# A change to a kernel

A Trainium2 kernel in raw Bass. Each change is traced through the code before it is run; then its result is given, and at the end why.

## The inputs

The reference program's inputs, by name, type and shape:

~~~text
x: float32 [4, 512, 256]
ctx_1024: float32 [4, 512, 256]
L0_ffn_kernel: bfloat16 [256, 256]
L0_ffn_input_scale: float32 [1]
L0_ffn_kernel_scale: float32 [1]
L0_ffn_bias: bfloat16 [256]
L1_xattn_Wq: float32 [256, 256]
L1_xattn_Wkv: float32 [512, 256]
L1_xattn_Wproj: float32 [256, 256]
L1_xattn_bproj: float32 [256]
L1_ffn_router_weight: float32 [8, 256]
L1_ffn_router_bias: float32 [8]
L1_ffn_gate_up_proj: float32 [8, 1024, 256]
L1_ffn_gate_up_proj_bias: float32 [8, 1024]
L1_ffn_down_proj: float32 [8, 256, 512]
L1_ffn_down_proj_bias: float32 [8, 256]
~~~

## The kernel

This version passes the check below. Parts that the changes do not touch are left out, as marked.

~~~python
from contextlib import ExitStack
import concourse.bass as bass
import numpy as np
from concourse import mybir
F32, F16, BF16, I32 = mybir.dt.float32, mybir.dt.float16, mybir.dt.bfloat16, mybir.dt.int32
ALU, ACT, AX = mybir.AluOpType, mybir.ActivationFunctionType, mybir.AxisListType
P = 128
B, S, D = 4, 512, 256
H, HD = 16, 16
T = S // P
KD = D // P
NT = B * T
# ... lines 13 to 16 left out
HH = H // 2
# ... lines 18 to 45 left out
    for half in range(2):
# ... lines 47 to 54 left out
    out["before"] = np.tile((np.arange(E)[None, :] < np.arange(E)[:, None]).astype(np.float32)[None], (P, 1, 1))
# ... lines 56 to 69 left out
def phase_a(nc, t, stack0_d, stack1_d, max_d, x_d, xt_d):
    with ExitStack() as ctx:
        def sb(name, shape, dt=F32):
            return ctx.enter_context(nc.sbuf_tensor(name, shape, dt))
        def sem(name):
            return ctx.enter_context(nc.semaphore(name))
# ... lines 76 to 92 left out
        t0 = [[sb(f"t0_{w}{i}", [P, 2, S], F16) for i in range(2)] for w in "qk"]
        v0 = [sb(f"v0_{i}", [P, T, D], F16) for i in range(2)]
        state = sb("state", [P, T - 1, P])
# ... lines 96 to 118 left out
        misc = ctx.enter_context(nc.psum_tensor("misc", [P, 2, 512], F32))
        sc = ctx.enter_context(nc.psum_tensor("sc", [P, 2, 512], F32))
# ... lines 121 to 145 left out
        r_sc, r_mask, r_hi, r_lo = (sem(f"r_{n}") for n in ("sc", "mask", "hi", "lo"))
        r_out, r_add = sem("r_out"), sem("r_add")
        quant = sem("quant")
        xq_tr, xq_cp = sem("xq_tr"), sem("xq_cp")
        ffn_mm, ffn_y, ffn_b, ffn_x = (sem(f"ffn_{n}") for n in ("mm", "y", "b", "x"))
        tr3, t3_hi, t3_lo = sem("tr3"), sem("t3_hi"), sem("t3_lo")
        c3_hi, c3_lo = sem("c3_hi"), sem("c3_lo")
        qk_mm, qk_hi, qk_lo = sem("qk_mm"), sem("qk_hi"), sem("qk_lo")
        v_mm, v_hi, v_lo = sem("v_mm"), sem("v_hi"), sem("v_lo")
        st1_out = [sem(f"st1_out{i}") for i in range(2)]
        rows_in = sem("rows_in")
        st1_in = [sem(f"st1_in{i}") for i in range(2)]
        m_sc, m_max = sem("m_sc"), sem("m_max")
        m_16 = sem("m_16")
        m_tr, m_cp = sem("m_tr"), sem("m_cp")
        m_out = sem("m_out")
        m_in = [sem(f"m_in{i}") for i in range(2)]
        v_cp = sem("v_cp")
        x_mid = sem("x_mid")
        x_back = sem("x_back")
        s_mm, s_exp = sem("s_mm"), sem("s_exp")
        p_hi, p_lo = sem("p_hi"), sem("p_lo")
        pv_mm = sem("pv_mm")
        o_rec, o_mul = sem("o_rec"), sem("o_mul")
        o_tr, o_hi, o_lo = sem("o_tr"), sem("o_hi"), sem("o_lo")
        x_bias = sem("x_bias")
        pr_mm, pr_x = sem("pr_mm"), sem("pr_x")
        la_bn, la_mv, la_ve, la_rs, la_out = (sem(f"la_{n}") for n in ("bn", "mv", "ve", "rs", "out"))
        tr4, t4_hi, t4_lo = sem("tr4"), sem("t4_hi"), sem("t4_lo")
        x_out = sem("x_out")
        flat = lambda ap: ap.rearrange("p t d -> p (t d)")
        LAST = B - 1
        SLOTS = 2 * H
        def prep_plan(b):
            yield 0.0, ("stats", b, 0)
            yield 0.1, ("rotate_k", b, 0)
            yield 0.6, ("normalise", b, 0)
            yield 0.7, ("split_ctx", b, 0)
            yield 1.1, ("rotate", b, 0)
            for (half, w), turn, low in (((0, 0), 1.9, 2.4), ((0, 1), 2.1, 2.6), ((1, 0), 3.2, 3.6), ((1, 1), 3.3, 3.7)):
                yield turn, ("turn0", b, (half, w))
                yield low, ("turn0_low", b, (half, w))
            for half, time in ((0, 3.9), (1, 8.0)):
                yield time, ("state", b, half)
                yield time + 0.55, ("state_sum", b, half)
                yield time + 1.0, ("state_low", b, half)
# ... lines 192 to 203 stand in the diff
                yield time + 0.5, ("v_low", b, u)
            yield 11.8, ("stats", b, 1)
            yield 12.3, ("normalise", b, 1)
            for i in range(3):
                yield 12.6 + i / 2, ("quantise", b, i)
            yield 14.0, ("turn_q", b, 0)
            yield 14.6, ("copy_q", b, 0)
            yield 14.7, ("linear", b, 0)
            yield 15.3, ("linear_add", b, 0)
            yield 15.6, ("stats", b, 2)
            yield 16.1, ("normalise", b, 2)
            for k in range(KD):
                yield 16.3 + k / 10, ("turn3", b, k)
                yield 16.8 + k / 10, ("turn3_low", b, k)
            yield 17.9, ("stack1", b, 0)
            yield 17.9, ("next_inputs", b, 0)
        def maxima_plan(b, half, first, last, rows):
            n = 2 * HH
            for i in range(n):
                yield first + i * (last - first) / n, ("maxima", b, (half, i // 2, i % 2))
            yield rows, ("max_split", b, half)
            yield rows + 0.3, ("max_turn", b, half)
            yield rows + 0.8, ("max_copy", b, half)
        def out_plan(b):
            yield 0.0, ("x_back", b, 0)
            yield 1.8, ("x_bias", b, 0)
            yield 2.0, ("divide", b, 3)
            for k in range(KD):
                yield 2.65 + k / 20, ("o_turn", b, k)
                yield 3.1 + k / 20, ("o_low", b, k)
            for u, time in enumerate((3.8, 4.35)):
                yield time, ("o_proj", b, u)
                yield time + 0.5, ("o_add", b, u)
            yield 4.9, ("stats_a", b, 0)
            yield 5.4, ("normalise_a", b, 0)
            for k, time in enumerate((5.9, 6.5)):
                yield time, ("turn4", b, k)
                yield time + 0.45, ("turn4_low", b, k)
            yield 7.5, ("out_store", b, 0)
        def in_order(*plans):
            yield from (step for _, step in sorted((s for plan in plans for s in plan), key=lambda s: s[0]))
        MAX1, MAX0 = (1.3, 12.5, 12.6), (19.0, 28.2, 28.5)
        def batch_steps(b, before, more):
            def attention():
                yield -0.3, ("stack1", b, 1)
                yield -0.2, ("banks", b, 0)
# ... lines 250 to 255 stand in the diff
                        yield slot + 0.5, ("values", b - 1, (H - 1, g))
                yield 1.7, ("take_v", b, 0)
                for g in range(3):
                    yield 8 * g + 10.0, ("divide", b, g)
            plans = [attention(), maxima_plan(b, 1, *MAX1)]
            if more:
                plans += [prep_plan(b + 1), maxima_plan(b + 1, 0, *MAX0)]
            if before:
                plans.append(out_plan(b - 1))
            return in_order(*plans)
        def end_steps(b):
            for g in range(2):
                yield "values", b, (H - 1, g)
            yield from in_order(out_plan(b))
        def start_steps():
            return in_order(prep_plan(0), maxima_plan(0, 0, *MAX0))
        BANKS = {"turn0": ("misc", 1), "state": ("misc", 1), "r_outs": ("misc", 1), "turn_q": ("misc", 2),
                 "linear": ("misc", 2), "turn3": ("misc", 1), "qk": ("misc", 1), "v": ("misc", 1),
                 "o_turn": ("misc", 1), "o_proj": ("misc", 1), "turn4": ("misc", 1),
                 "r_scores": ("sc", 2), "maxima": ("sc", 2), "max_turn": ("sc", 1)}
        bank_no = {}
        def bank(name, arg, i=0):
            pair, n = bank_no[name, arg]
            return (misc if pair == "misc" else sc)[:, (n + i) % 2, :]
        def run(steps, engine, loop=True):
            used = {"misc": 0, "sc": 0}
            def emit(order):
                for name, b, arg in order:
                    if name in BANKS:
                        pair, n = BANKS[name]
                        bank_no[name, arg] = (pair, used[pair])
                        used[pair] += n
                    if name in steps:
                        steps[name](b, arg)
            emit(start_steps())
            emit(batch_steps(0, False, True))
            if loop:
                with engine.Fori(1, LAST) as i:
                    emit(batch_steps(i, True, True))
            else:
                for i in range(1, LAST):
                    emit(batch_steps(i, True, True))
            emit(batch_steps(LAST, True, False))
            emit(end_steps(LAST))
        block = ctx.enter_context(nc.Block())
        @block.sync
        def _(sp):
            n_const = [0]
            def const(dst, src):
                sp.dma_start(dst, src).then_inc(const_in, 16)
                n_const[0] += 1
            def load_x(b):
                sp.dma_start(x_p[:], t["x"].rearrange("(b t p) d -> b p t d", b=B, t=T)[b]).then_inc(x_in, 16)
            def load_ctx(b):
                for dst, name in ((ctx_n, "ctx"), (ctx_s, "ctx_swapped")):
                    sp.dma_start(dst[:], t[name].rearrange("(b t p) d -> b p t d", b=B, t=T)[b]).then_inc(ctx_in, 16)
                sp.dma_start(ctx_t[:], t["ctx_t"].rearrange("(k p) (b n) -> b p k n", k=KD, b=B)[b]).then_inc(ctx_in, 16)
            load_x(0)
            const(ident[:], t["ident"])
            const(w8_raw[:], t["L0_ffn_kernel"].rearrange("(k p) d -> p k d", k=KD))
            const(s_in[:], t["L0_ffn_input_scale"][None, :].to_broadcast([P, 1]))
            const(s_k[:], t["L0_ffn_kernel_scale"][None, :].to_broadcast([P, 1]))
            const(wq_raw, t["wq_t"].rearrange("(k p) d -> p k d", k=KD))
            const(wp_raw, t["wp_t"].rearrange("(k p) d -> p k d", k=KD))
            const(wkv_raw, t["wkv_t"].rearrange("(k p) d -> p k d", k=KD))
            const(q_cos[:], t["q_cos"])
            const(q_sin[:], t["q_sin"])
            const(k_cos[:], t["k_cos"])
            const(k_sin[:], t["k_sin"])
            const(causal[:], t["causal"])
            const(chunk_decay[:], t["chunk_decay"])
            const(bias0[:], t["L0_ffn_bias"][None, :].to_broadcast([P, D]))
            const(biasp[:], t["L1_xattn_bproj"][None, :].to_broadcast([P, D]))
            assert n_const[0] == N_CONST
            sp.wait_ge(zeros_ok, 4)
            for i in range(2):
# ... lines 332 to 339 left out
            def turn0_low(b, arg):
# ... lines 341 to 347 left out
                if (half, w) == (0, 1):
                    stack0(b, 0)
            def stack0(b, half):
# ... lines 351 to 356 left out
            def qk_low(b, n):
# ... lines 358 to 372 left out
            def max_copy(b, half):
# ... lines 374 to 383 left out
                    sp.wait_ge(v0_lo, b + 1)
                    sp.wait_ge(rot_k, (b + 1) * 2)
                    sp.wait_ge(c3_lo, b + 1)
                    sp.wait_ge(upd, (b + 1) * 2)
                    load_ctx(b + 1)
                    sp.wait_ge(ln_out, (b + 1) * 3)
                    sp.wait_ge(x_mid, (b + 1) * 16)
                    load_x(b + 1)
            def x_back_(b, _):
                sp.wait_ge(x_mid, (b + 1) * 16)
                need(sp, x_out, b * 3 * 16)
                sp.dma_start(x_a[:], x_d.rearrange("(b t) p d -> b p t d", b=B)[b]).then_inc(x_back, 16)
            def out_store(b, _):
                sp.wait_ge(pr_x, (b + 1) * 2)
                sp.dma_start(x_d.rearrange("(b t) p d -> b p t d", b=B)[b], x_a[:]).then_inc(x_out, 16)
                sp.wait_ge(t4_lo, (b + 1) * 2)
                for hl in range(2):
                    sp.dma_start(xt_d[hl][b], o_t[hl][:]).then_inc(x_out, 16)
            run({"turn0_low": turn0_low, "stack0": stack0, "qk_low": qk_low, "stack1": stack1, "max_copy": max_copy,
                 "next_inputs": next_inputs, "x_back": x_back_, "out_store": out_store}, sp, loop=False)
            sp.wait_ge(x_out, B * 3 * 16)
        @block.gpsimd
        def _(pool):
            pool.memset(half_power[:], -0.5).then_inc(const_ok, 1)
            for buf in (kz0[0], kz0[1], kz1[0], kz1[1]):
                pool.memset(buf[:], 0.0).then_inc(zeros_ok, 1)
            pool.wait_ge(const_in, N_CONST * 16)
            pool.wait_ge(const_ok, CONSTS)
            def root(ve_t, rs_t, s_ve, s_rs, n):
                pool.wait_ge(s_ve, n)
                pool.tensor_tensor(rs_t[:], ve_t[:], half_power[:], ALU.pow).then_inc(s_rs, 1)
            def stats(b, j):
                root(ve, rstd, ln_ve, ln_rs, b * 3 + j + 1)
            def rotate_k(b, _):
                pool.wait_ge(ctx_in, (b + 1) * 48)
                need(pool, tr0, b * 4)
                need(pool, upd, b * 2)
                pool.tensor_tensor(k_r[:], ctx_n[:], k_cos[:], ALU.mult)
                pool.tensor_tensor(ctx_s[:], ctx_s[:], k_sin[:], ALU.mult).then_inc(rot_k, 1)
                pool.wait_ge(rot_k, b * 2 + 1)
                pool.tensor_tensor(k_r[:], k_r[:], ctx_s[:], ALU.add).then_inc(rot_k, 1)
            def split_ctx(b, _):
                pool.wait_ge(v0_hi, b + 1)
# ... lines 427 to 447 stand in the diff
            act.wait_ge(const_in, N_CONST * 16)
            for hl, w_raw in ((wq, wq_raw), (wkv, wkv_raw), (wp, wp_raw)):
                act.activation(hl[0][:], w_raw, ACT.Copy, scale=WS).then_inc(w16_hi, 1)
            def split_ctx(b, _):
                act.wait_ge(ctx_in, (b + 1) * 48)
                need(act, r_out, b * 8)
                act.activation(v0[0][:], ctx_n[:], ACT.Copy).then_inc(v0_hi, 1)
                need(act, v_mm, b * 2)
                act.activation(c3[0][:], ctx_t[:], ACT.Copy).then_inc(c3_hi, 1)
            def turn0(b, arg):
                half, w = arg
                if half == 0:
                    need(act, st0_out[0], b * 4 * 16)
                    need(act, st0_out[1], b * 4 * 16)
                    need(act, r_out, b * 8)
                act.wait_ge(tr0, b * 4 + 2 * half + w + 1)
                act.activation(t0[w][0][:, half, :], bank("turn0", arg), ACT.Copy).then_inc(t0_hi, 1)
            def state_low(b, half):
# ... lines 466 to 472 stand in the diff
                    act.wait_ge(r_mask, b * 16 + n + 1)
                    need(act, r_out, b * 8 + half * 4 + c - 1)
                    act.activation(rs[0][:, c % 2, 4 * g:4 * g + 4, :], rm[:, n % 2], ACT.Copy).then_inc(r_hi, 1)
            def turn3(b, k):
                act.wait_ge(tr3, b * 2 + k + 1)
                need(act, qk_mm, b * 4)
                act.activation(x3[0][:, k, :], bank("turn3", k), ACT.Copy).then_inc(t3_hi, 1)
            def qk(b, n):
                act.wait_ge(qk_mm, b * 4 + n + 1)
                need(act, st1_out[n % 2], (b * 4 + 2 * (n // 2)) * 16)
                act.activation(t1[0][:, n % 2, :], bank("qk", n), ACT.Copy, scale=1 / WS).then_inc(qk_hi, 1)
            def v(b, u):
                act.wait_ge(v_mm, b * 2 + u + 1)
                need(act, v_cp, b * 2)
                act.activation(v_next[0][:, 2 * u:2 * u + 2, :, 0:HD],
                               bank("v", u).rearrange("p (t h d) -> p t h d", t=2, h=H),
                               ACT.Copy, scale=1 / WS).then_inc(v_hi, 1)
            def score(b, arg):
                h, g = arg
                for kt in range(2 * g, 2 * g + 2):
                    act.wait_ge(s_mm, b * 64 + h * 4 + kt + 1)
                    if kt % 2 == 0:
                        need(act, p_lo, b * 32 + 2 * h + g - 1)
                    act.activation(p32[:, g, kt % 2, :], st[:, kt % 2, :], ACT.Exp, scale=QSCALE).then_inc(s_exp, 1)
                act.wait_ge(s_exp, b * 64 + h * 4 + 2 * g + 2)
                need(act, pv_mm, b * 16 + h - 1)
                act.activation(ph[:, h % 2, 2 * g:2 * g + 2, :], p32[:, g], ACT.Copy).then_inc(p_hi, 1)
            def o_turn(b, k):
                act.wait_ge(x_back, (b + 1) * 16)
                act.wait_ge(o_tr, b * 2 + k + 1)
                act.activation(o_t[0][:, k, :], bank("o_turn", k), ACT.Copy).then_inc(o_hi, 1)
            def turn4(b, k):
# ... lines 505 to 511 stand in the diff
            def steps(sem_):
                count = [0]
                def done(ins):
                    count[0] += 1
                    ins.then_inc(sem_, 1)
                    dve.wait_ge(sem_, count[0])
                return done, count
            def to_e4m3(v, m, dst, done):
                done(dve.tensor_scalar(m.bitcast(I32), v.bitcast(I32), 0x7F800000, None, ALU.bitwise_and))
                done(dve.tensor_scalar(m, m, 2.0 ** -6, 1.5 * 2.0 ** 20, ALU.max, ALU.mult))
                done(dve.tensor_tensor(v, v, m, ALU.add))
                done(dve.tensor_tensor(v, v, m, ALU.subtract))
                done(dve.tensor_scalar(m, v, 1.1 * 2.0 ** 119, 0.0, ALU.mult, ALU.mult))
                return dve.tensor_tensor(dst, v, m, ALU.add)
            dve.wait_ge(const_in, N_CONST * 16)
            dve.tensor_copy(ident16[:], ident[:]).then_inc(const_ok, 1)
            dve.tensor_copy(ident_bf[:], ident[:]).then_inc(const_ok, 1)
            dve.memset(v_next[0][:, :, :, HD:HD + 1], 1.0).then_inc(const_ok, 1)
            dve.memset(v_next[1][:, :, :, HD:HD + 1], 0.0).then_inc(const_ok, 1)
            done, count = steps(w8_step)
            dve.reciprocal(r_in[:], s_in[:])
            dve.tensor_tensor(s_both[:], s_in[:], s_k[:], ALU.mult)
            done(dve.reciprocal(r_k[:], s_k[:]))
            done(dve.tensor_scalar(w8a, w8_raw[:].rearrange("p k d -> p (k d)"), r_k[:, 0:1], None, ALU.mult))
            done(to_e4m3(w8a, w8b, w8[:].rearrange("p k d -> p (k d)"), done))
            assert count[0] == W8_STEPS
            for n, (hl, w_raw) in enumerate(((wq, wq_raw), (wkv, wkv_raw), (wp, wp_raw))):
                dve.wait_ge(w16_hi, n + 1)
                dve.scalar_tensor_tensor(hl[1][:], w_raw, WS, hl[0][:], ALU.mult, ALU.subtract).then_inc(w16_lo, 1)
            dve.wait_ge(w16_lo, 3)
            def variance(x, bn6_, mv_, ve_, s_bn, s_mv, s_ve, n):
                for i in range(T):
                    ins = dve.bn_stats(bn6_[:, i, :], x[:, i, :])
                ins.then_inc(s_bn, 1)
                dve.wait_ge(s_bn, n)
                mean, diff, dev, sq = (mv_[:, i, :] for i in range(4))
                k = (n - 1) * 3
                dve.tensor_tensor(mean, bn6_[:, :, 1], bn6_[:, :, 4], ALU.add)
                dve.tensor_tensor(diff, bn6_[:, :, 1], bn6_[:, :, 4], ALU.subtract)
                dve.tensor_tensor(dev, bn6_[:, :, 2], bn6_[:, :, 5], ALU.add).then_inc(s_mv, 1)
                dve.wait_ge(s_mv, k + 1)
                dve.tensor_tensor(sq, diff, diff, ALU.mult)
# ... lines 554 to 564 left out
            def stats(b, j):
                if j == 0:
                    dve.wait_ge(x_in, (b + 1) * 16)
                    need(dve, ln_out, b * 3)
                if j == 1:
                    dve.wait_ge(r_add, (b + 1) * 8)
                if j == 2:
                    dve.wait_ge(ffn_x, (b + 1) * 2)
                variance(x_p, bn6, mv, ve, ln_bn, ln_mv, ln_ve, b * 3 + j + 1)
            def normalise(b, j):
                if j == 0:
                    need(dve, tr3, b * 2)
                if j == 2:
                    dve.wait_ge(rot_q, (b + 1) * 2)
                    need(dve, tr4, (b - 1) * 2)
                centre(x_p, x_b if j == 1 else x_n, mv, rstd, ln_rs, ln_out, b * 3 + j + 1)
            def rotate(b, _):
                dve.wait_ge(ln_out, b * 3 + 1)
                need(dve, tr0, b * 4)
                need(dve, quant, b * QUANT_STEPS)
                two = lambda a: a[:].rearrange("p t (i two) -> p (t i) two", two=2)
                dve.tensor_tensor(q_r[:], x_n[:], q_cos[:], ALU.mult)
                for i in range(2):
                    ins = dve.tensor_tensor(two(q_s)[:, :, i], two(x_n)[:, :, 1 - i], two(q_sin)[:, :, i], ALU.mult)
                ins.then_inc(rot_q, 1)
                dve.wait_ge(rot_q, b * 2 + 1)
                dve.tensor_tensor(q_r[:], q_r[:], q_s[:], ALU.add).then_inc(rot_q, 1)
            def turn0_low(b, arg):
                half, w = arg
                dve.wait_ge(t0_hi, b * 4 + 2 * half + w + 1)
                dve.tensor_tensor(t0[w][1][:, half, :], bank("turn0", arg), t0[w][0][:, half, :],
                                  ALU.subtract).then_inc(t0_lo, 1)
            def state_sum(b, half):
                n = (b * 2 + half) * 5
                dve.wait_ge(upd, b * 2 + half + 1)
                need(dve, state_hi, b * 2 + half)
                need(dve, state_lo, b * 2 + half)
                u = bank("state", half).rearrange("p (c n) -> p c n", c=T)
                dve.tensor_tensor(state[:, 0], u[:, 0], chunk_decay[:, half], ALU.mult).then_inc(state_ok, 1)
                for c in range(1, T - 1):
                    dve.wait_ge(state_ok, n + 2 * c - 1)
                    dve.tensor_tensor(state[:, c], u[:, c], state[:, c - 1], ALU.add).then_inc(state_ok, 1)
                    dve.wait_ge(state_ok, n + 2 * c)
                    dve.tensor_tensor(state[:, c], state[:, c], chunk_decay[:, half], ALU.mult).then_inc(state_ok, 1)
# ... lines 609 to 615 stand in the diff
                    dve.wait_ge(r_sc, b * 16 + n + 1)
                    need(dve, r_hi, b * 16 + n - 1)
                    need(dve, r_lo, b * 16 + n - 1)
                    dve.tensor_tensor(rm[:, n % 2], bank("r_scores", arg, g).rearrange("p (h n) -> p h n", h=4),
                                      causal[:, None, :].to_broadcast([P, 4, P]), ALU.mult).then_inc(r_mask, 1)
            def r_add_(b, arg):
                half, c = arg
                dve.wait_ge(r_out, b * 8 + half * 4 + c + 1)
                xs = x_p[:, c, half * P:(half + 1) * P]
                dve.tensor_tensor(xs, bank("r_outs", arg)[:, 0:P], xs, ALU.add).then_inc(r_add, 1)
            def quantise(b, i):
                count = [(0, 3, 5)[i]]
                def done(ins):
                    count[0] += 1
                    ins.then_inc(quant, 1)
                    dve.wait_ge(quant, b * QUANT_STEPS + count[0])
                v, m = flat(qa[:]), flat(qb[:])
                if i == 0:
                    dve.wait_ge(ln_out, b * 3 + 2)
                    dve.wait_ge(tr0, (b + 1) * 4)
                    done(dve.tensor_scalar(v, flat(x_b[:]), r_in[:, 0:1], None, ALU.mult))
                    done(dve.tensor_scalar(m.bitcast(I32), v.bitcast(I32), 0x7F800000, None, ALU.bitwise_and))
                    done(dve.tensor_scalar(m, m, 2.0 ** -6, 1.5 * 2.0 ** 20, ALU.max, ALU.mult))
                if i == 1:
                    done(dve.tensor_tensor(v, v, m, ALU.add))
                    done(dve.tensor_tensor(v, v, m, ALU.subtract))
                if i == 2:
                    done(dve.tensor_scalar(m, v, 1.1 * 2.0 ** 119, 0.0, ALU.mult, ALU.mult))
                    need(dve, xq_tr, b * 2)
                    done(dve.tensor_tensor(flat(x_q[:]), v, m, ALU.add))
                    assert count[0] == QUANT_STEPS
            def copy_q(b, _):
                for k in range(KD):
                    dve.wait_ge(xq_tr, b * 2 + k + 1)
                    need(dve, ffn_mm, b * 2)
                    dve.tensor_copy(xq_t[:, k, :], bank("turn_q", 0, k)[:, 0:256].bitcast(BF16)).then_inc(xq_cp, 1)
            def linear_add(b, _):
                for u in range(2):
                    n = b * 2 + u + 1
                    dve.wait_ge(ffn_mm, n)
                    need(dve, ffn_b, n - 1)
                    dve.tensor_scalar(y_a[:].rearrange("p t d -> p (t d)"), bank("linear", 0, u),
                                      s_both[:, 0:1], None, ALU.mult).then_inc(ffn_y, 1)
# ... lines 659 to 665 left out
            def turn3_low(b, k):
                dve.wait_ge(t3_hi, b * 2 + k + 1)
                dve.tensor_tensor(x3[1][:, k, :], bank("turn3", k), x3[0][:, k, :], ALU.subtract).then_inc(t3_lo, 1)
            def qk_low(b, n):
                dve.wait_ge(qk_hi, b * 4 + n + 1)
                dve.scalar_tensor_tensor(t1[1][:, n % 2, :], bank("qk", n), 1 / WS, t1[0][:, n % 2, :],
                                         ALU.mult, ALU.subtract).then_inc(qk_lo, 1)
            def v_low(b, u):
# ... lines 674 to 677 left out
            def maxima(b, arg):
                half, h, g = arg
                for i in range(2):
# ... lines 681 to 684 left out
                    dve.tensor_reduce(neg_max[:, qt, h % 2, h // 2:h // 2 + 1], bank("maxima", arg, i), AX.X,
# ... lines 686 to 690 left out
                dve.wait_ge(m_16, b * 4 + half * 2 + 1)
                dve.tensor_tensor(max16[:, :, :, 1, :], neg_max[:], max16[:, :, :, 0, :],
                                  ALU.subtract).then_inc(m_16, 1)
            def max_copy(b, half):
                dve.wait_ge(m_tr, b * 2 + half + 1)
                need(dve, m_out, (b * 2 + half) * 16)
                dve.tensor_copy(max_t[:], bank("max_turn", half)[0:4 * HP, 0:256].bitcast(F16)).then_inc(m_cp, 1)
            def take_v(b, _):
                need(dve, pv_mm, b * 16)
                dve.wait_ge(v_lo, (b + 1) * 2)
                for hl in range(2):
                    dve.tensor_copy(v_cur[hl][:], v_next[hl][:]).then_inc(v_cp, 1)
            def divide(b, g):
                dve.wait_ge(pv_mm, b * 16 + 4 * g + 4)
                need(dve, o_mul, b * 4 + g)
                o = pv[:, g % 2, 0:4 * T * (HD + 1)].rearrange("p (h q d) -> p h q d", h=4, q=T)
                dve.reciprocal(rden[:], o[:, :, :, HD]).then_inc(o_rec, 1)
                if g == 0:
                    need(dve, o_tr, b * 2)
                dve.wait_ge(o_rec, b * 4 + g + 1)
                dst = o_n[:].rearrange("p q (g h d) -> p g h q d", g=4, h=4)[:, g]
                dve.tensor_tensor(dst, o[:, :, :, 0:HD], rden[:, :, :, None].to_broadcast([P, 4, T, HD]),
                                  ALU.mult).then_inc(o_mul, 1)
            def x_bias_(b, _):
                dve.wait_ge(x_back, (b + 1) * 16)
                dve.tensor_tensor(x_a[:], x_a[:], biasp[:, None, :].to_broadcast([P, T, D]), ALU.add).then_inc(x_bias, 1)
            def o_low(b, k):
                dve.wait_ge(o_hi, b * 2 + k + 1)
                dve.tensor_tensor(o_t[1][:, k, :], bank("o_turn", k), o_t[0][:, k, :], ALU.subtract).then_inc(o_lo, 1)
            def o_add(b, u):
                dve.wait_ge(x_bias, b + 1)
                dve.wait_ge(pr_mm, b * 2 + u + 1)
                xs = x_a[:, 2 * u:2 * u + 2, :].rearrange("p t d -> p (t d)")
                dve.scalar_tensor_tensor(xs, bank("o_proj", u), 1 / WS, xs, ALU.mult, ALU.add).then_inc(pr_x, 1)
            def stats_a(b, _):
                dve.wait_ge(pr_x, (b + 1) * 2)
                variance(x_a, bn6_a, mv_a, ve_a, la_bn, la_mv, la_ve, b + 1)
            def normalise_a(b, _):
                if not (isinstance(b, int) and b + 2 > LAST):
                    dve.wait_ge(rot_q, (b + 3) * 2)
                centre(x_a, x_n, mv_a, rstd_a, la_rs, la_out, b + 1)
            def turn4_low(b, k):
# ... lines 733 to 739 stand in the diff
                 "stats_a": stats_a, "normalise_a": normalise_a, "turn4_low": turn4_low}, dve)
        @block.tensor
        def _(pe):
            pe.wait_ge(const_ok, CONSTS)
            pe.wait_ge(w16_lo, 3)
            pe.wait_ge(w8_step, W8_STEPS)
            THREE = ((0, 0), (0, 1), (1, 0))
            read = {"misc": [None, None], "sc": [None, None]}
            def take(name, arg, read_by, i=0):
                last = read[bank_no[name, arg][0]]
                if last[0] is not None:
                    pe.wait_ge(*last[0])
                last[:] = [last[1], read_by]
                return bank(name, arg, i)
            def banks(b, _):
                read["misc"][:] = [(qk_lo, b * 4 + 3), (qk_lo, b * 4 + 4)]
                read["sc"][:] = [(m_max, b * 64 + 32), (m_cp, b * 2 + 1)]
            def turn(to, src, col):
                for i in range(T):
                    ins = pe.transpose(to[:, i * P:(i + 1) * P], src[:, i, col * P:(col + 1) * P], ident[:])
                return ins
            def turn0(b, arg):
                half, w = arg
                to = take("turn0", arg, (t0_lo, b * 4 + 2 * half + w + 1))
                pe.wait_ge(rot_q if w == 0 else rot_k, (b + 1) * 2)
                turn(to, q_r if w == 0 else k_r, half).then_inc(tr0, 1)
            def state_(b, half):
                to = take("state", half, (state_ok, (b * 2 + half) * 5 + 5))
                pe.wait_ge(rot_k, (b + 1) * 2)
                for c in range(T - 1):
                    cols = slice(half * P, (half + 1) * P)
                    ins = pe.matmul(to[:, c * P:(c + 1) * P], k_r[:, c, cols], ctx_n[:, c, cols],
                                    start=True, stop=True)
                ins.then_inc(upd, 1)
            def r_scores(b, arg):
                half, c = arg
                if c == 0:
                    pe.wait_ge(st0_in, (b * 2 + half + 1) * 12 * 16)
                tok = slice(c * P, (c + 1) * P)
                for g in range(2):
                    n = half * 8 + c * 2 + g
                    to = take("r_scores", arg, (r_mask, b * 16 + n + 1), g)
                    for i in range(4):
                        pair, par = 2 * g + i // 2, i % 2
                        ins = pe.matmul(to[:, i * P:(i + 1) * P], kz0[par][0:KR, pair, tok], sq0[0:KR, pair, tok],
                                        start=True, stop=True)
                    ins.then_inc(r_sc, 1)
            def r_outs(b, arg):
                half, c = arg
                tok = slice(c * P, (c + 1) * P)
                to = take("r_outs", arg, (r_add, b * 8 + half * 4 + c + 1))
                first = True
                if c:
                    pe.wait_ge(state_lo, b * 2 + half + 1)
                    for qi, si in THREE:
                        pe.matmul(to[:, 0:P], t0[0][qi][:, half, tok], state_s[si][:, c - 1, :],
                                  start=first, stop=False, skip_group_check=True)
                        first = False
                if c == 0 and half == 0:
                    pe.wait_ge(v0_lo, b + 1)
                for h in range(HH):
# ... lines 801 to 803 left out
                    for si, vi in THREE:
                        ins = pe.matmul(to[:, h * HD:(h + 1) * HD], rs[si][:, c % 2, h, :],
                                        v0[vi][:, c, col:col + HD], start=first, stop=True, skip_group_check=True)
                        first = False
                ins.then_inc(r_out, 1)
            def turn_q(b, _):
                pe.wait_ge(quant, (b + 1) * QUANT_STEPS)
                for k in range(KD):
                    to = take("turn_q", 0, (xq_cp, b * 2 + k + 1), k)
# ... lines 813 to 816 left out
            def linear(b, _):
                for u in range(2):
                    to = take("linear", 0, (ffn_y, b * 2 + u + 1), u)
# ... lines 820 to 826 left out
            def turn3(b, k):
                to = take("turn3", k, (t3_lo, b * 2 + k + 1))
                pe.wait_ge(ln_out, (b + 1) * 3)
                turn(to, x_n, k).then_inc(tr3, 1)
            def qk(b, n):
                w, m = 1 - n // 2, n % 2
                to = take("qk", n, (qk_lo, b * 4 + n + 1))
                pe.wait_ge(*((t3_lo, (b + 1) * 2) if w == 0 else (c3_lo, b + 1)))
                src, wt = (x3, wq) if w == 0 else (c3, wkv)
                for j, (wi, xi) in enumerate(THREE):
# ... lines 837 to 840 left out
            def v(b, u):
                to = take("v", u, (v_lo, b * 2 + u + 1))
                for i in range(2):
                    tok = slice((2 * u + i) * P, (2 * u + i + 1) * P)
                    for j, (xi, wi) in enumerate(THREE):
# ... lines 846 to 849 left out
            def maxima(b, arg):
# ... lines 851 to 853 left out
                for i in range(2):
                    qt = 2 * g + i
                    to = take("maxima", arg, (m_max, b * 64 + half * 32 + h * T + qt + 1), i)
                    pe.matmul(to, sq1[0:KR, half, h // 2, qt * P:(qt + 1) * P], kz1[h % 2][0:KR, half, h // 2, :],
                              start=True, stop=True).then_inc(m_sc, 1)
            def max_turn(b, half):
                to = take("max_turn", half, (m_cp, b * 2 + half + 1))
# ... lines 861 to 865 left out
            def score(b, arg):
                h, g = arg
                half, pair, par = h // HH, (h % HH) // 2, h % 2
                if h % HH == 0 and g == 0:
                    pe.wait_ge(m_in[half], (b + 1) * 16)
                    if half == 0:
                        pe.wait_ge(rows_in, 2 * 16)
                for kt in range(2 * g, 2 * g + 2):
                    need(pe, s_exp, b * 64 + h * 4 + kt - 1)
                    pe.matmul(st[:, kt % 2, :], kz1[par][0:MR, half, pair, kt * P:(kt + 1) * P],
                              sq1[0:MR, half, pair, :], start=True, stop=True).then_inc(s_mm, 1)
            def values(b, arg):
                h, part = arg
                g = h // 4
                if h % 4 == 0 and part == 0:
                    need(pe, o_mul, b * 4 + g - 1)
                if h == 0 and part == 0:
                    pe.wait_ge(v_cp, (b + 1) * 2)
                if part == 0:
                    pe.wait_ge(p_lo, b * 32 + 2 * h + 2)
                o = pv[:, g % 2, 0:4 * T * (HD + 1)].rearrange("p (h q d) -> p h q d", h=4, q=T)
                parts = (ph, pl)
                for qt in range(2 * part, 2 * part + 2):
                    for kt in range(T):
                        for j, (pi, vi) in enumerate(THREE):
                            ins = pe.matmul(o[:, h % 4, qt, :], parts[pi][:, h % 2, kt, qt * P:(qt + 1) * P],
                                            v_cur[vi][:, kt, h, :], start=(kt == 0 and j == 0),
                                            stop=(kt == T - 1 and j == 2))
                if part == 1:
                    ins.then_inc(pv_mm, 1)
            def o_turn(b, k):
                to = take("o_turn", k, (o_lo, b * 2 + k + 1))
                pe.wait_ge(o_mul, (b + 1) * 4)
                turn(to, o_n, k).then_inc(o_tr, 1)
            def o_proj(b, u):
                to = take("o_proj", u, (pr_x, b * 2 + u + 1))
                pe.wait_ge(o_lo, (b + 1) * 2)
                for i in range(2):
                    tok = slice((2 * u + i) * P, (2 * u + i + 1) * P)
                    for j, (oi, wi) in enumerate(THREE):
# ... lines 906 to 909 left out
            def turn4(b, k):
                to = take("turn4", k, (t4_lo, b * 2 + k + 1))
                pe.wait_ge(la_out, b + 1)
                turn(to, x_n, k).then_inc(tr4, 1)
            run({"banks": banks, "turn0": turn0, "state": state_, "r_scores": r_scores, "r_outs": r_outs,
                 "turn_q": turn_q, "linear": linear, "turn3": turn3, "qk": qk, "v": v, "maxima": maxima,
                 "max_turn": max_turn, "score": score, "values": values, "o_turn": o_turn, "o_proj": o_proj,
                 "turn4": turn4}, pe)
# ... lines 918 to 921 left out
def phase_m(nc, t, out, x_d, xt_d, raw, raw_b, w_loaded):
    with ExitStack() as ctx:
        def sb(name, shape, dt=F32):
            return ctx.enter_context(nc.sbuf_tensor(name, shape, dt))
        def sem(name):
            return ctx.enter_context(nc.semaphore(name))
# ... lines 928 to 936 left out
        ident, before = sb("ident_m", [P, P]), sb("before", [P, E, E])
# ... lines 938 to 1067 left out
        def _(dve):
# ... lines 1069 to 1092 left out
            assert count[0] == RT_SUB
# ... lines 1094 to 1099 left out
            assert count[0] == RT_STEPS
# ... lines 1101 to 1161 left out
        def _(pe):
# ... lines 1163 to 1165 left out
            for tile in range(NT):
                b, tok = tile // T, slice((tile % T) * P, (tile % T + 1) * P)
                for j, (xi, wi) in enumerate(THREE):
# ... lines 1169 to 1187 left out
            def gate_up(e, k, u):
# ... lines 1189 to 1192 left out
                for g, (mm, ok) in enumerate(((gate_mm, gate_ok), (up_mm, up_ok))):
                    need(pe, ok, n - 1)
                    for j, (wi, xi) in enumerate(THREE):
# ... lines 1196 to 1200 left out
            def down(e, k, u):
# ... lines 1202 to 1207 left out
                for i in range(4):
                    for j, (hi, wi) in enumerate(THREE):
# ... lines 1210 to 1253 left out
~~~

## The check

Each version is built for the chip and then run in the instruction-level simulator with its race detector on. The run must end, and the outputs must be finite and agree with the reference within bounds. A version can fail by a data race, a semaphore race, a deadlock, NaN or inf, wrong values, a read of memory that it has not written, or a refusal by the build. The simulator fills memory that was never written with NaN and refuses most reads of bytes that still belong to an earlier tile.

## Change 1, to the kernel above

~~~diff
--- before.py
+++ after.py
@@ -192,12 +192,15 @@
             for n, time in enumerate((4.45, 8.3, 17.0, 17.1)):
                 yield time, ("qk", b, n)
                 yield time + 0.5, ("qk_low", b, n)
-            for half, first in enumerate((4.5, 8.0)):
+            for half, first in enumerate((4.3, 7.9)):
                 for c in range(T):
                     time = first + 0.75 * c
                     yield time, ("r_scores", b, (half, c))
-                    yield time + 1.0, ("r_outs", b, (half, c))
-                    yield time + 1.5, ("r_add", b, (half, c))
+                    yield time + 0.3, ("r_mask", b, (half, c))
+                    yield time + 0.4, ("r_high", b, (half, c))
+                    yield time + 0.5, ("r_low", b, (half, c))
+                    yield time + 1.2, ("r_outs", b, (half, c))
+                    yield time + 1.7, ("r_add", b, (half, c))
             yield 7.0, ("stack0", b, 1)
             for u, time in enumerate((9.4, 10.9)):
                 yield time, ("v", b, u)
@@ -250,6 +253,7 @@
                 for slot in range(SLOTS):
                     h, g = slot // 2, slot % 2
                     yield slot - 0.1, ("score", b, (h, g))
+                    yield slot + 0.45, ("split_p", b, (h, g))
                     if h:
                         yield slot + 0.5, ("values", b, (h - 1, g))
                     elif before:
@@ -427,21 +431,21 @@
                 pool.tensor_tensor(v0[1][:], ctx_n[:], v0[0][:], ALU.subtract).then_inc(v0_lo, 1)
                 pool.wait_ge(c3_hi, b + 1)
                 pool.tensor_tensor(c3[1][:], ctx_t[:], c3[0][:], ALU.subtract).then_inc(c3_lo, 1)
-            def r_scores(b, arg):
+            def r_low(b, arg):
                 half, c = arg
                 for g in range(2):
                     n = half * 8 + c * 2 + g
                     pool.wait_ge(r_hi, b * 16 + n + 1)
                     pool.tensor_tensor(rs[1][:, c % 2, 4 * g:4 * g + 4, :], rm[:, n % 2],
                                        rs[0][:, c % 2, 4 * g:4 * g + 4, :], ALU.subtract).then_inc(r_lo, 1)
-            def score(b, arg):
+            def split_p(b, arg):
                 h, g = arg
                 pool.wait_ge(p_hi, b * 32 + 2 * h + g + 1)
                 pool.tensor_tensor(pl[:, h % 2, 2 * g:2 * g + 2, :], p32[:, g], ph[:, h % 2, 2 * g:2 * g + 2, :],
                                    ALU.subtract).then_inc(p_lo, 1)
             def stats_a(b, _):
                 root(ve_a, rstd_a, la_ve, la_rs, b + 1)
-            run({"stats": stats, "rotate_k": rotate_k, "split_ctx": split_ctx, "r_scores": r_scores, "score": score,
+            run({"stats": stats, "rotate_k": rotate_k, "split_ctx": split_ctx, "r_low": r_low, "split_p": split_p,
                  "stats_a": stats_a}, pool)
         @block.scalar
         def _(act):
@@ -466,7 +470,7 @@
                 act.wait_ge(state_ok, (b * 2 + half + 1) * 5)
                 need(act, r_out, b * 8 + half * 4)
                 act.activation(state_s[0][:], state[:], ACT.Copy).then_inc(state_hi, 1)
-            def r_scores(b, arg):
+            def r_high(b, arg):
                 half, c = arg
                 for g in range(2):
                     n = half * 8 + c * 2 + g
@@ -505,7 +509,7 @@
                 act.wait_ge(tr4, b * 2 + k + 1)
                 act.wait_ge(pr_mm, (b + 1) * 2)
                 act.activation(o_t[0][:, k, :], bank("turn4", k), ACT.Copy).then_inc(t4_hi, 1)
-            run({"split_ctx": split_ctx, "turn0": turn0, "state_low": state_low, "r_scores": r_scores,
+            run({"split_ctx": split_ctx, "turn0": turn0, "state_low": state_low, "r_high": r_high,
                  "turn3": turn3, "qk": qk, "v": v, "score": score, "o_turn": o_turn, "turn4": turn4}, act)
         @block.vector
         def _(dve):
@@ -609,7 +613,7 @@
             def state_low(b, half):
                 dve.wait_ge(state_hi, b * 2 + half + 1)
                 dve.tensor_tensor(state_s[1][:], state[:], state_s[0][:], ALU.subtract).then_inc(state_lo, 1)
-            def r_scores(b, arg):
+            def r_mask_(b, arg):
                 half, c = arg
                 for g in range(2):
                     n = half * 8 + c * 2 + g
@@ -733,7 +737,7 @@
                 dve.wait_ge(t4_hi, b * 2 + k + 1)
                 dve.tensor_tensor(o_t[1][:, k, :], bank("turn4", k), o_t[0][:, k, :], ALU.subtract).then_inc(t4_lo, 1)
             run({"stats": stats, "normalise": normalise, "rotate": rotate, "turn0_low": turn0_low,
-                 "state_sum": state_sum, "state_low": state_low, "r_scores": r_scores, "r_add": r_add_,
+                 "state_sum": state_sum, "state_low": state_low, "r_mask": r_mask_, "r_add": r_add_,
                  "quantise": quantise, "copy_q": copy_q, "linear_add": linear_add, "turn3_low": turn3_low,
                  "qk_low": qk_low, "v_low": v_low, "maxima": maxima, "max_split": max_split, "max_copy": max_copy,
                  "take_v": take_v, "divide": divide, "x_bias": x_bias_, "o_low": o_low, "o_add": o_add,
~~~

### Trace

1. The diff, hunk by hunk.
   - `prep_plan`: the bases move from (4.5, 8.0) to (4.3, 7.9). New steps `r_mask` +0.3, `r_high` +0.4 and `r_low` +0.5 appear. `r_outs` moves from +1.0 to +1.2, `r_add` from +1.5 to +1.7. Touches the issue order of the tensor, vector, scalar and gpsimd engines, `rm`, `rs`.
   - `attention`: a new `split_p` step at slot + 0.45.
   - gpsimd: `r_scores` becomes `r_low` (`rs[1]`, `r_lo`), `score` becomes `split_p` (`pl`, `p_lo`), and the run table follows.
   - scalar: `r_scores` becomes `r_high` (`rs[0]`, `r_hi`), with its run table.
   - vector: `r_scores` becomes `r_mask_` (`rm`, `r_mask`), registered under "r_mask".
   - No operand, shape, semaphore target or buffer changes.

2. Name lookup. `run` numbers banks with `if name in BANKS`, and BANKS holds "r_scores" but not "r_mask". Does the vector body then find a bank? It calls `bank("r_scores", arg, g)`, and every engine walks the full order, so `bank_no["r_scores", arg]` is set when the "r_scores" step passes, 0.3 earlier. The key is overwritten only one batch later. Each new step name has a table entry on exactly one engine, and the tensor engine still runs `r_scores`. Naming is sound.

3. Bank totals. Per batch `sc` gets 8 x 2 (r_scores) + 32 x 2 (maxima) + 2 (max_turn) = 82 uses, even and unchanged, so the parity assumed by `Fori` survives. The last `sc` uses are still maxima half 0 and its `max_turn` at 28.5, and the last `misc` uses are qk 2 and 3 at 17.0 and 17.1, as `banks` declares.

4. The rm/rs ring. For chunk c, `r_mask` g=0 has n = 2c and waits `r_hi` and `r_lo` for 2c-1, which is chunk c-1's first pair. Those steps sit at 0.75(c-1)+0.4 and +0.5, before 0.75c+0.3. `r_high` needs `r_out` for chunk c-2, whose `r_outs` is at 0.75(c-2)+1.2 = 0.75c-0.3, earlier than 0.75c+0.4. On the tensor engine chunk order is sc0, sc1, out0, sc2, out1, sc3, out2, out3, the same as before. These waits close.

5. `split_p`. On gpsimd it moves from slot-0.1 to slot+0.45. `values` part 0 for h waits `p_lo` at `b * 32 + 2 * h + 2`, the pair from slot 2h+1; its `split_p` is at 2h+1.45 and `values(h,0)` is at 2h+2.5. The scalar `score` for the next slot waits `p_lo` b*32+2h+g-1, two slots back. Both are earlier in gpsimd order. What new neighbour can come in between? `stats`, `rotate_k`, `split_ctx`, `r_low` and `stats_a`; none shown depends on the moved `split_p` being late. No fault found here.

6. The `sc` pair is shared by r_scores and maxima. `take` waits on the reader of the use two back, since there are two banks:
   `if last[0] is not None: pe.wait_ge(*last[0])`, then `last[:] = [last[1], read_by]`.
   After r_scores (half, c) the list holds `r_mask` for g=0 and for g=1. The next `sc` use, a maxima with i=0, therefore waits for `r_mask` g=0. In the old code the vector engine's mask step shared the r_scores step, so any later maxima on either engine came after it. Now there is a 0.3 wide gap. Does any maxima step fall in it?

7. Times. `maxima_plan(b, 1, *MAX1)` with n = 16 gives 1.3 + i x 11.2/16 = 1.3 + 0.7i: 1.3, 2.0, 2.7, 3.4, 4.1, 4.8, 5.5, 6.2, 6.9, 7.6, 8.3, 9.0, 9.7, 10.4, 11.1, 11.8. It runs in the same `batch_steps` as `prep_plan(b + 1)`.
   r_scores to r_mask windows, half 0: 4.3–4.6, 5.05–5.35, 5.8–6.1, 6.55–6.85. Maxima neighbours are 4.1/4.8, 4.8/5.5, 5.5/6.2 and 6.2/6.9, so none is inside.
   Half 1: 7.9–8.2 (7.6/8.3) none, 8.65–8.95 (8.3/9.0) none, 9.4–9.7 with a maxima at 9.7, and 10.15–10.45 with a maxima at 10.4.
   The 9.7 case is a near tie decided by rounding; on an exact tie the stable sort keeps maxima first, since that plan precedes prep in `plans`. The 10.4 case is strict: i=13, arg (1, 6, 1), before mask (1, 3) at 10.45.

8. Trace of the 10.4 case in `batch_steps(0, False, True)`.
   - Tensor engine: `r_scores(1, (1, 3))` issues n = 14 and 15, then maxima (1, 6, 1). Its `take` for i=0 waits `r_mask` >= 1*16+14+1 = 31.
   - Vector engine: its order has maxima (1, 6, 1) at 10.4, then `r_mask` (1, 3) at 10.45. `r_mask` stands at 30 until that latter step.
   - The vector maxima reduces `bank("maxima", arg, i)`, product of `pe.matmul(...).then_inc(m_sc, 1)`. The lines with its wait, 681 to 684, are left out, but `m_sc` is the semaphore raised for that read, and reducing the bank needs it.
   - So the vector engine waits for `m_sc` of a matmul that the tensor engine has not issued, and the tensor engine waits for `r_mask` 31 that only the vector engine can raise.

9. Could something free the cycle? The Trainium skill's PSUM page says ScalarE and VectorE queues are strict FIFO, so the mask cannot overtake the maxima step. MATMULs stay in program order, and the blocked wait stands in the tensor stream. No other engine increments `r_mask` or `m_sc` in the printed lines. In the old plan r_scores (1, 3) sat at 8.0+2.25 = 10.25 on both engines, ahead of 10.4, so no such crossing existed.

10. Remaining places. `start_steps` runs prep alone with maxima from 19.0, so no crossing happens there and the first trip of prep completes. In `misc`, r_outs to r_add keeps the 0.5 gap; it is not pursued further, as the stall of step 8 does not depend on it.

11. Weighing. Names, bank parity and the rm/rs ring hold. The crossing of step 8 is fixed by program order, so it holds on every schedule and is reached in batch 0 before any output is complete. The forecast is that the tensor and vector engines wait on each other for ever.

Verdict before the run: it deadlocks (chance of passing: 4 in 100).

### Result

The version deadlocked.

~~~text
DeadlockException: Deadlock detected!
simulate(): machine quiescent with 22 timeline(s) still parked — deadlock:
  core 0 I-1069: parked on SemWait { wait: SyncWait { sync_type: semaphore, id: 141, ant_name: Some("tr3"), wait_mode: sem_ge_imm, wait_value: Some(1), wait_reg: None }, receive_overhead_ns: 8 }
  core 0 I-121: parked on SemWait { wait: SyncWait { sync_type: semaphore, id: 148, ant_name: Some("qk_lo"), wait_mode: sem_ge_imm, wait_value: Some(3), wait_reg: None }, receive_overhead_ns: 0 }
  core 0 I-2569: parked on SemWait { wait: SyncWait { sync_type: semaphore, id: 133, ant_name: Some("r_add"), wait_mode: sem_ge_imm, wait_value: Some(8), wait_reg: None }, receive_overhead_ns: 7 }
[cut]
~~~

## Trying a fix

The message, cut after three of its 22 timelines, does not name step 8's pair. `r_add` >= 8 fits `stats` j=1 on the vector engine with b=0, at 11.8. Base 7.9 puts the eighth `r_add`, of (1, 3), at 7.9+2.25+1.7 = 11.85, behind that wait on the same engine, already in `start_steps`. `tr3` >= 1 is scalar `turn3` downstream; `qk_lo` >= 3 likely the sync engine. The old time was 11.75. Step 8's crossing, `maxima` at 10.4 inside 10.15–10.45, is real but later. A repair by these bases must put the add before 11.8 and every mask before the next `maxima`. Base 7.8 does both; a shorter `r_add` offset alone leaves the crossing.

~~~diff
--- before.py
+++ after.py
@@ -193,5 +193,5 @@
                 yield time, ("qk", b, n)
                 yield time + 0.5, ("qk_low", b, n)
-            for half, first in enumerate((4.3, 7.9)):
+            for half, first in enumerate((4.3, 7.8)):
                 for c in range(T):
                     time = first + 0.75 * c
~~~

The last `r_add` moves to 11.75, before 11.8. Half 1 windows become 7.8–8.1, 8.55–8.85, 9.3–9.6 and 10.05–10.35, clear of `maxima` at 8.3, 9.0, 9.7 and 10.4. `r_outs` and `r_add` regain the passing kernel's times in both halves, so the `misc` order is kept. The risk is `r_scores` at 7.8 after `stack0` at 7.0, whose left-out waits likely rest on half 0 scores at 6.55, and `split_p` in later batches. Both look closed. Chance of passing: 88 in 100.

The patched version passed the check.

The pass bears out the ordering cause: the eighth `r_add`, at 11.75, now precedes `stats` at 11.8. The patch cures it, gives up none of the new steps and adds no wait; the patched version was not run on a chip. The cause calls step 8's crossing "real"; that rests on the left-out lines 681 to 684, and no run tested it alone. Three of these margins are only 0.05: this one, the mask at 10.35 before `maxima` at 10.4, and the mask at 6.85 before `maxima` at 6.9.

## Why change 1 failed

The deciding rule comes from the code: an engine must not wait for a count that only its own later work lets grow. `in_order` sorts by time, and every engine walks that one order. Before the change, only the step times kept the last add ahead of the statistics. A chip would hang too (not run): the wait is unsatisfiable in the vector engine's own program order, and the Trainium skill's page on debugging hangs names unsatisfiable semaphore waits as a cause.

The trace in hindsight. The outcome was reached by a wrong cause. Step 8 decided it, with a crossing in `batch_steps(0, False, True)`, which the run does not reach. Step 10 is false: "the first trip of prep completes"; it stops at `stats`. Step 11 is false: "reached in batch 0"; the vector engine stops earlier, in `start_steps`. Its forecast of two engines that wait on each other is false too: the vector engine waits for its own later step. Step 3 has a false time that decides nothing: `max_turn` of half 0 is at 28.5+0.3 = 28.8, and 28.5 is `max_split`. Steps 1 and 10 had the moved `r_add` in hand but never compared it with `stats`.

The crossing itself (maxima 10.4, `r_mask` 10.45) recounts correctly but rests on left-out lines for the `m_sc` wait, and the results do not settle it. The patched version lacks it: by its times, no maxima step falls between an `r_scores` step and its `r_mask`.

To carry over. When a change shifts times in a sorted issue plan, recompute, for each wait on a count that the same engine raises, the step that brings the count to the awaited value, and check that it comes before the wait, beginning with the first prologue pass.
